# First full version of a three-layer CIN kernel in raw Bass: symmetric pair products, a product ring, ScalarE spreading, GpSimd pooling and a folded output projection

A Trainium2 kernel in raw Bass, reviewed for correctness before it was run.

## The reference

~~~python
import numpy as np
import jax
import jax.numpy as jnp
def _softmax(x, axis=-1):
    return jax.nn.softmax(x, axis=axis)
def _gelu(x):
    return jax.nn.gelu(x, approximate=True)
def _silu(x):
    return jax.nn.silu(x)
def _sigmoid(x):
    return jax.nn.sigmoid(x)
def _layernorm(x, axis=-1, eps=1e-05):
    m = jnp.mean(x, axis=axis, keepdims=True)
    v = jnp.var(x, axis=axis, keepdims=True)
    return (x - m) / jnp.sqrt(v + eps)
def _scatter_add(tgt, idx, src, axis=0):
    return tgt.at[idx].add(src)
def _segment_sum(src, seg, n):
    return jax.ops.segment_sum(src, seg, n)
kernel_name = 'mk_rec_standalone_d1_rec_r8_23d28b'
def setup_inputs(seed: int=0):
    np.random.seed(seed)
    _w = jnp.asarray
    def _rec_inputs():
        import jax
        import jax.numpy as jnp
        _rk = jax.random.key(seed)
        r_inputs = -0.000611745 + 1.00059 * jax.random.normal(jax.random.fold_in(_rk, 1), (2048, 39, 16), jnp.float32)
        return r_inputs
    r_inputs = _rec_inputs()
    def _L0_rec_setup():
        import jax, jax.numpy as jnp
        import numpy as np
        B, M, K = (512, 39, 16)
        CIN_LAYERS = [128, 128, 128]
        key = jax.random.key(seed)
        ks = jax.random.split(key, 8)
        inputs = jax.random.normal(ks[0], (B, M, K), jnp.float32)
        params = {}
        h = M
        for i, f in enumerate(CIN_LAYERS):
            params[f'W{i}'] = jax.random.normal(ks[1 + 2 * i], (h * M, f), jnp.float32) * 0.05
            params[f'b{i}'] = jnp.zeros((f,), jnp.float32)
            h = f // 2
        out_size = sum((f // 2 for f in CIN_LAYERS))
        params['W_lin'] = jax.random.normal(ks[7], (out_size, 1), jnp.float32) * 0.05
        return {'inputs': inputs, **params}
    _L0_rec_all = _L0_rec_setup()
    _L0_rec_in = {k: v for k, v in _L0_rec_all.items() if k in ('W0', 'b0', 'W1', 'b1', 'W2', 'b2', 'W_lin')}
    del _L0_rec_all
    return {'r_inputs': r_inputs, 'L0_rec_W0': _L0_rec_in['W0'], 'L0_rec_b0': _L0_rec_in['b0'], 'L0_rec_W1': _L0_rec_in['W1'], 'L0_rec_b1': _L0_rec_in['b1'], 'L0_rec_W2': _L0_rec_in['W2'], 'L0_rec_b2': _L0_rec_in['b2'], 'L0_rec_W_lin': _L0_rec_in['W_lin']}
def reference(r_inputs, L0_rec_W0, L0_rec_b0, L0_rec_W1, L0_rec_b1, L0_rec_W2, L0_rec_b2, L0_rec_W_lin):
    import jax
    import jax.numpy as jnp
    def _L0_rec_ref(inputs, W0, b0, W1, b1, W2, b2, W_lin):
        import jax, jax.numpy as jnp
        import numpy as np
        B, M, K = (512, 39, 16)
        CIN_LAYERS = [128, 128, 128]
        Ws = [W0, W1, W2]
        bs = [b0, b1, b2]
        x0 = inputs
        prev = inputs
        results = []
        for i, f in enumerate(CIN_LAYERS):
            h = prev.shape[1]
            Wr = Ws[i].reshape(h, M, f)
            z = jax.nn.relu(jnp.einsum('bhk,bmk,hmf->bfk', prev, x0, Wr) + bs[i][None, :, None])
            half = f // 2
            results.append(z[:, :half])
            prev = z[:, half:]
        pooled = jnp.sum(jnp.concatenate(results, axis=1), axis=-1)
        return pooled @ W_lin
    y = _L0_rec_ref(r_inputs, L0_rec_W0, L0_rec_b0, L0_rec_W1, L0_rec_b1, L0_rec_W2, L0_rec_b2, L0_rec_W_lin)
    return y
_drawn_inputs = setup_inputs
def setup_inputs(seed=0):
    import zlib
    import numpy as np
    out = dict(_drawn_inputs(seed))
    spreads = {'L0_rec_b0': (0.0, 0.1), 'L0_rec_b1': (0.0, 0.1), 'L0_rec_b2': (0.0, 0.458)}
    factors = {}
    for name, (base, spread) in spreads.items():
        noise = np.random.default_rng([zlib.crc32(name.encode()), seed]).standard_normal(out[name].shape)
        drawn = base * np.exp(spread * noise) if base else spread * noise
        out[name] = jnp.asarray(drawn.astype(out[name].dtype))
    for name, factor in factors.items():
        out[name] = (out[name] * factor).astype(out[name].dtype)
    return out
~~~

## The kernel

A first version; none has passed the check yet.

The kernel computes the whole three-layer compressed interaction network for 2048 samples in 32 blocks of 64 samples, with 16 × 64 columns per block. Layer 0 folds W0 with its mirror, so only 20 cyclic offsets of the 39 fields are multiplied. Layers 1 and 2 multiply two rotated copies of the previous features by broadcast field rows and feed the PE through an eight-slot ring. ScalarE applies bias and ReLU, GpSimd sums over the embedding columns, and a final ones-matmul reduces the weighted sums to the output, with hand-written semaphores overlapping the blocks.

~~~python
from contextlib import ExitStack
import concourse.bass as bass
from concourse import mybir
F32 = mybir.dt.float32
ALU = mybir.AluOpType
ACT = mybir.ActivationFunctionType
P = 128
QUAD = 32
BANK = 512
def cin_kernel(nc, x, w0, w0_mirror, w1, w2, b0, b1, b2, w_lin, out, dims):
    BATCH, M, K, F = dims
    HALF = F // 2
    NBLK = x.shape[0]
    NB = x.shape[2]
    BB = NB // K
    D = (M + 1) // 2
    DPC = P // M
    C0 = -(-D // DPC)
    ROWS0 = [min(DPC, D - DPC * c) * M for c in range(C0)]
    QPT = P // QUAD
    T = -(-M // QPT)
    ROWS = [min(QPT, M - QPT * t) * QUAD for t in range(T)]
    CH = 2 * T
    NH = NB // BANK
    RING = 8
    U = 2
    assert NH == 2 and 2 * CH % RING == 0 and NBLK % U == 0 and HALF == 2 * QUAD and M % 2 == 1
    STEPS = NBLK // U
    PAIR_LOADS = 2 * DPC
    SMALL = 7
    TREE = (NB // BB).bit_length() - 2 + (BANK // BB).bit_length() - 2
    assert BATCH == P // QUAD * BANK
    with ExitStack() as ctx:
        def sb(name, shape):
            return ctx.enter_context(nc.sbuf_tensor(name, shape, F32))
        def ps(name, shape):
            return ctx.enter_context(nc.psum_tensor(name, shape, F32))
        def sem(name):
            return ctx.enter_context(nc.semaphore(name))
        w0_sb = sb("w0_sb", [P, C0, F])
        w0m_sb = sb("w0m_sb", [P, C0, F])
        w1_sb = sb("w1_sb", [P, CH, F])
        w2_sb = sb("w2_sb", [P, CH, HALF])
        bias = sb("bias", [P, 3])
        wl_col = sb("wl_col", [P, 2])
        ones = sb("ones", [P, QUAD])
        x_rep = sb("x_rep", [P, NB])
        x_rot = sb("x_rot", [P, C0, NB])
        x_bc = sb("x_bc", [P, U, T, NB])
        prev = [[sb(f"prev{l}{a}", [P, NB]) for a in range(2)] for l in (1, 2)]
        prod = sb("prod", [P, RING, NB])
        res01 = sb("res01", [P, NB])
        res2 = sb("res2", [P, BANK])
        sum01 = sb("sum01", [P, BB])
        sum2 = sb("sum2", [P, BB])
        pool01 = sb("pool01", [P, BATCH])
        pool2 = sb("pool2", [P, BATCH])
        y_sb = sb("y_sb", [P, BANK])
        acc0 = ps("acc0", [P, NH, BANK])
        acc1 = ps("acc1", [P, NH, BANK])
        acc2 = ps("acc2", [P, BANK])
        acc_y = ps("acc_y", [P, BANK])
        w0_loaded = sem("w0_loaded")
        w0_cleared = sem("w0_cleared")
        w0_ready = sem("w0_ready")
        w1_loaded = sem("w1_loaded")
        w2_loaded = sem("w2_loaded")
        small_loaded = sem("small_loaded")
        ones_ready = sem("ones_ready")
        pairs_loaded = sem("pairs_loaded")
        bc_loaded = [sem(f"bc_loaded{u}") for u in range(U)]
        prod0_ready = sem("prod0_ready")
        prod_ready = sem("prod_ready")
        chunk_used = sem("chunk_used")
        acc0_full = sem("acc0_full")
        prev_ready = [sem(f"prev{l}_ready") for l in (1, 2)]
        res01_ready = sem("res01_ready")
        res2_ready = sem("res2_ready")
        tree = sem("tree")
        sum01_ready = sem("sum01_ready")
        sum2_ready = sem("sum2_ready")
        pooled = sem("pooled")
        y_ready = sem("y_ready")
        y_copied = sem("y_copied")
        y_stored = sem("y_stored")
        block = ctx.enter_context(nc.Block())
        @block.sync
        def _(sp):
            def load_pairs(i):
                for d in range(DPC):
                    rows = slice(M * d, M * d + M)
                    nc_d = (D - 1 - d) // DPC + 1
                    base = x[i, d:d + 1, :]
                    sp.dma_start(x_rep[rows, :], x[i, 0:M, :]).then_inc(pairs_loaded, 16)
                    src = bass.AP(tensor=base.tensor, offset=base.offset, ap=[[NB, M], [DPC * NB, nc_d], [1, NB]])
                    sp.dma_start(x_rot[rows, 0:nc_d, :], src).then_inc(pairs_loaded, 16)
            def load_bc(i, u):
                for q in range(QPT):
                    nt = (M - 1 - q) // QPT + 1
                    base = x[i, q:q + 1, :]
                    src = bass.AP(tensor=base.tensor, offset=base.offset, ap=[[0, QUAD], [QPT * NB, nt], [1, NB]])
                    sp.dma_start(x_bc[QUAD * q:QUAD * q + QUAD, u, 0:nt, :], src).then_inc(bc_loaded[u], 16)
            for c in range(C0):
                r = ROWS0[c]
                sp.dma_start(w0_sb[0:r, c, :], w0[DPC * M * c:DPC * M * c + r, :]).then_inc(w0_loaded, 16)
                lo = M if c == 0 else 0
                sp.dma_start(w0m_sb[lo:r, c, :],
                             w0_mirror[DPC * M * c + lo:DPC * M * c + r, :]).then_inc(w0_loaded, 16)
            load_pairs(0)
            sp.dma_start(bias[:, 0:1], b0).then_inc(small_loaded, 16)
            sp.dma_start(bias[:, 1:2], b1).then_inc(small_loaded, 16)
            for g in range(2):
                sp.dma_start(bias[HALF * g:HALF * g + HALF, 2:3], b2[0:HALF, :]).then_inc(small_loaded, 16)
                sp.dma_start(wl_col[HALF * g:HALF * g + HALF, 1:2],
                             w_lin[2 * HALF:3 * HALF, :]).then_inc(small_loaded, 16)
            sp.dma_start(wl_col[:, 0:1], w_lin[0:2 * HALF, :]).then_inc(small_loaded, 16)
            load_bc(0, 0)
            sp.dma_start(w1_sb[:], w1).then_inc(w1_loaded, 16)
            sp.wait_ge(acc0_full, 1)
            load_pairs(1)
            load_bc(1, 1)
            sp.dma_start(w2_sb[:], w2).then_inc(w2_loaded, 16)
            with sp.Fori(0, STEPS - 1) as j:
                for u in range(U):
                    i = j * U + u
                    sp.wait_ge(acc0_full, i + 2)
                    load_pairs(i + 2)
                    sp.wait_ge(prod_ready, i * (2 * CH) + 2 * CH)
                    load_bc(i + 2, u)
            sp.wait_ge(y_copied, 1)
            y_rows = y_sb[0:P - QUAD + 1:QUAD, :]
            sp.dma_start(out, y_rows).then_inc(y_stored, 16)
            sp.wait_ge(y_stored, 16)
        @block.vector
        def _(dve):
            def products0(i):
                dve.wait_ge(pairs_loaded, i * (16 * PAIR_LOADS) + 16 * PAIR_LOADS)
                for c in range(C0):
                    r = x_rot[0:ROWS0[c], c, :]
                    nc.vector.tensor_tensor(r, r, x_rep[0:ROWS0[c], :], ALU.mult).then_inc(prod0_ready, 1)
            def products(i, j, u, layer):
                if layer == 1:
                    dve.wait_ge(bc_loaded[u], j * (16 * QPT) + 16 * QPT)
                first = i * (2 * CH) + (layer - 1) * CH
                for c in range(CH):
                    a, t = divmod(c, T)
                    if t == 0:
                        dve.wait_ge(prev_ready[layer - 1], i * 2 + a + 1)
                    dve.wait_ge(chunk_used, first + c + 1)
                    k = ROWS[t]
                    nc.vector.tensor_tensor(prod[0:k, ((layer - 1) * CH + c) % RING, :], prev[layer - 1][a][0:k, :],
                                            x_bc[0:k, u, t, :], ALU.mult).then_inc(prod_ready, 1)
            nc.vector.memset(ones[:], 1.0).then_inc(ones_ready, 1)
            nc.vector.memset(w0m_sb[0:M, 0, :], 0.0).then_inc(w0_cleared, 1)
            dve.wait_ge(w0_cleared, 1)
            dve.wait_ge(w0_loaded, 2 * 16 * C0)
            for c in range(C0):
                r = ROWS0[c]
                nc.vector.tensor_tensor(w0_sb[0:r, c, :], w0_sb[0:r, c, :], w0m_sb[0:r, c, :],
                                        ALU.add).then_inc(w0_ready, 1)
            products0(0)
            with dve.Fori(0, STEPS - 1) as j:
                for u in range(U):
                    i = j * U + u
                    products(i, j, u, 1)
                    products0(i + 1)
                    products(i, j, u, 2)
            for u in range(U):
                i = (STEPS - 1) * U + u
                products(i, STEPS - 1, u, 1)
                if u < U - 1:
                    products0(i + 1)
                products(i, STEPS - 1, u, 2)
            dve.wait_ge(y_ready, 1)
            nc.vector.tensor_copy(y_sb[:], acc_y[:]).then_inc(y_copied, 1)
        @block.tensor
        def _(pe):
            def layer0(i, first=False):
                if not first:
                    pe.wait_ge(res01_ready, i * 2 - 1)
                for c in range(C0):
                    pe.wait_ge(prod0_ready, i * C0 + c + 1)
                    k = ROWS0[c]
                    for h in range(NH):
                        mm = nc.tensor.matmul(acc0[:, h, :], w0_sb[0:k, c, :],
                                              x_rot[0:k, c, BANK * h:BANK * h + BANK],
                                              start=(c == 0), stop=(c == C0 - 1))
                mm.then_inc(acc0_full, 1)
            def layer1(i):
                pe.wait_ge(res01_ready, i * 2)
                for c in range(CH):
                    pe.wait_ge(prod_ready, i * (2 * CH) + c + 1)
                    k = ROWS[c % T]
                    for h in range(NH):
                        mm = nc.tensor.matmul(acc1[:, h, :], w1_sb[0:k, c, :],
                                              prod[0:k, c % RING, BANK * h:BANK * h + BANK],
                                              start=(c == 0), stop=(c == CH - 1))
                    mm.then_inc(chunk_used, 1)
            def layer2(i):
                pe.wait_ge(res2_ready, i)
                for c in range(CH):
                    pe.wait_ge(prod_ready, i * (2 * CH) + CH + c + 1)
                    k = ROWS[c % T]
                    for h in range(NH):
                        mm = nc.tensor.matmul(acc2[HALF * h:HALF * h + HALF, :], w2_sb[0:k, c, :],
                                              prod[0:k, (CH + c) % RING, BANK * h:BANK * h + BANK],
                                              start=(c == 0), stop=(c == CH - 1))
                    mm.then_inc(chunk_used, 1)
            pe.sem_inc(chunk_used, RING)
            pe.wait_ge(w0_ready, C0)
            layer0(0, first=True)
            pe.wait_ge(w1_loaded, 16)
            pe.wait_ge(w2_loaded, 16)
            with pe.Fori(0, STEPS - 1) as j:
                for u in range(U):
                    i = j * U + u
                    layer1(i)
                    layer0(i + 1)
                    layer2(i)
            for u in range(U):
                i = (STEPS - 1) * U + u
                layer1(i)
                if u < U - 1:
                    layer0(i + 1)
                layer2(i)
            pe.wait_ge(ones_ready, 1)
            pe.wait_ge(pooled, 2 * NBLK)
            for g, pool in enumerate((pool01, pool2)):
                for q in range(P // QUAD):
                    mm = nc.tensor.matmul(acc_y[QUAD * q:QUAD * q + QUAD, :], ones[:],
                                          pool[:, BANK * q:BANK * q + BANK],
                                          start=(g == 0), stop=(g == 1))
            mm.then_inc(y_ready, 1)
        @block.scalar
        def _(act):
            def spread(dst, acc, layer):
                src = acc[HALF:P, :, :].rearrange("p h n -> p (h n)")
                for g in range(2):
                    op = nc.scalar.activation(dst[0][HALF * g:HALF * g + HALF, :], src, ACT.Relu,
                                              bias=bias[HALF:P, layer:layer + 1])
                op.then_inc(prev_ready[layer], 1)
                for q in range(QPT):
                    h = HALF + QUAD * ((q + 1) % 2)
                    op = nc.scalar.activation(dst[1][QUAD * q:QUAD * q + QUAD, :],
                                              acc[h:h + QUAD, :, :].rearrange("p h n -> p (h n)"), ACT.Relu,
                                              bias=bias[h:h + QUAD, layer:layer + 1])
                op.then_inc(prev_ready[layer], 1)
            def keep01(acc, layer):
                nc.scalar.activation(res01[HALF * layer:HALF * layer + HALF, :],
                                     acc[0:HALF, :, :].rearrange("p h n -> p (h n)"), ACT.Relu,
                                     bias=bias[0:HALF, layer:layer + 1]).then_inc(res01_ready, 1)
            def evacuate0(i):
                act.wait_ge(acc0_full, i + 1)
                spread(prev[0], acc0, 0)
                act.wait_ge(sum01_ready, i)
                keep01(acc0, 0)
            def evacuate1(i):
                act.wait_ge(chunk_used, i * (2 * CH) + RING + CH)
                spread(prev[1], acc1, 1)
                keep01(acc1, 1)
            def evacuate2(i):
                act.wait_ge(chunk_used, i * (2 * CH) + RING + 2 * CH)
                act.wait_ge(sum2_ready, i)
                nc.scalar.activation(res2[:], acc2[:], ACT.Relu, bias=bias[:, 2:3]).then_inc(res2_ready, 1)
            def weigh(i, pool, total, ready, g):
                act.wait_ge(ready, i + 1)
                act.wait_ge(small_loaded, 16 * SMALL)
                nc.scalar.activation(pool[:, bass.ds(i * BB, BB)], total[:], ACT.Copy,
                                     scale=wl_col[:, g:g + 1]).then_inc(pooled, 1)
            act.wait_ge(small_loaded, 16 * SMALL)
            evacuate0(0)
            with act.Fori(0, STEPS - 1) as j:
                for u in range(U):
                    i = j * U + u
                    evacuate1(i)
                    evacuate0(i + 1)
                    weigh(i, pool01, sum01, sum01_ready, 0)
                    evacuate2(i)
                    weigh(i, pool2, sum2, sum2_ready, 1)
            for u in range(U):
                i = (STEPS - 1) * U + u
                evacuate1(i)
                if u < U - 1:
                    evacuate0(i + 1)
                weigh(i, pool01, sum01, sum01_ready, 0)
                evacuate2(i)
                weigh(i, pool2, sum2, sum2_ready, 1)
        @block.gpsimd
        def _(pool):
            def channel_sum(buf, total, width, step, done):
                n = 0
                while width > 2 * BB:
                    width //= 2
                    nc.gpsimd.tensor_tensor(buf[:, 0:width], buf[:, 0:width], buf[:, width:2 * width],
                                            ALU.add).then_inc(tree, 1)
                    n += 1
                    pool.wait_ge(tree, step + n)
                nc.gpsimd.tensor_tensor(total[:], buf[:, 0:BB], buf[:, BB:2 * BB], ALU.add).then_inc(done, 1)
                return n
            with pool.Fori(0, NBLK) as i:
                pool.wait_ge(res01_ready, i * 2 + 2)
                n = channel_sum(res01, sum01, NB, i * TREE, sum01_ready)
                pool.wait_ge(res2_ready, i + 1)
                channel_sum(res2, sum2, BANK, i * TREE + n, sum2_ready)
def kernel(r_inputs, L0_rec_W0, L0_rec_b0, L0_rec_W1, L0_rec_b1, L0_rec_W2, L0_rec_b2, L0_rec_W_lin):
    import numpy as np
    import concourse.bacc as bacc
    from concourse.bass_utils import run_bass_kernel_spmd
    x, W0, W1, W2 = (np.asarray(a) for a in (r_inputs, L0_rec_W0, L0_rec_W1, L0_rec_W2))
    BATCH, M, K = x.shape
    F = W0.shape[1]
    H = F // 2
    BB = 1024 // K
    D = (M + 1) // 2
    xb = x.reshape(BATCH // BB, BB, M, K).transpose(0, 2, 3, 1).reshape(BATCH // BB, M, K * BB)
    xb = np.concatenate([xb, xb[:, 0:D - 1]], axis=1)
    d, i = np.divmod(np.arange(D * M), M)
    W0 = W0.reshape(M, M, F)
    w0, w0_mirror = W0[i, (i + d) % M], W0[(i + d) % M, i]
    T = -(-M // 4)
    a, t, q, r = np.meshgrid(np.arange(2), np.arange(T), np.arange(4), np.arange(32), indexing="ij")
    row = ((32 * ((q + a) % 2) + r) * M + np.minimum(4 * t + q, M - 1)).reshape(2 * T, 128)
    w1, w2 = W1[row].transpose(1, 0, 2), W2[row][:, :, 0:H].transpose(1, 0, 2)
    ins = {"x": xb, "w0": w0, "w0_mirror": w0_mirror, "w1": w1, "w2": w2,
           "b0": np.asarray(L0_rec_b0).reshape(F, 1), "b1": np.asarray(L0_rec_b1).reshape(F, 1),
           "b2": np.asarray(L0_rec_b2).reshape(F, 1), "w_lin": np.asarray(L0_rec_W_lin)}
    nc = bacc.Bacc("TRN2", target_bir_lowering=False, num_devices=1)
    arrays, args = {}, []
    for name, v in ins.items():
        arrays[name] = np.ascontiguousarray(v)
        args.append(nc.dram_tensor(name, v.shape, mybir.dt.from_np(v.dtype), kind="ExternalInput").ap())
    args.append(nc.dram_tensor("out", (4, BATCH // 4), F32, kind="ExternalOutput").ap())
    cin_kernel(nc, *args, (BATCH, M, K, F))
    r = run_bass_kernel_spmd(nc, [arrays], core_ids=[0])
    return r.results[0]["out"].reshape(BATCH, 1)
~~~

## The check

The check is the build for the chip, then a run in the instruction-level simulator with its race detector on. The run must end, and the outputs must be finite and agree with the reference within bounds. The ways it can end:

A. it passes
B. a data race: two accesses to the same memory (SBUF, PSUM or DRAM) that nothing orders, a PSUM bank conflict among them
C. a semaphore race: a wait that different increments can meet, or an increment or clear that is not ordered with a wait and can change what the wait sees
D. deadlock or hang: instructions wait on each other for ever, whether the build finds the cycle, the simulator stops, or the run times out
E. NaN or inf turns up in an output or on the way
F. wrong values: finite, but they differ from the reference by more than the check allows
G. a read of memory that was never written or still holds another tile's data, or an access out of bounds
H. the build refuses the kernel: no space, an operand or instruction that the hardware rules do not allow, or a check of the builder such as low-precision accumulation
I. the chip stops the program with an error

## The review, before the run

Sizes: D=20, DPC=3, C0=7, ROWS0=6×117 then 78, T=10, ROWS=9×128 then 96, CH=20, STEPS=16, SMALL=7, TREE=3+2=5.

**Space.** SBUF adds up to about 211.6 KB per partition, against about 208 KiB usable by the Trainium skill's SBUF page. That is tight but fits. PSUM takes 2+2+1+1 banks.

**x_rot and x_rep (single buffer).** `load_pairs(i + 2)` follows `sp.wait_ge(acc0_full, i + 2)`, so layer0(i+1) has finished. Its matmuls waited for all seven `prod0_ready` increments, so DVE has also finished with `x_rep`. Only one set of pair loads is in flight, and DVE waits for its full 96, so no partial count can satisfy the wait.

**x_bc.** Each half has its own semaphore. Reload waits for `prod_ready` ≥ 40(i+1), after both product layers of block i. The last wait is 15·64+64=1024, and 16 loads of 64 give exactly that.

**prod ring.** Global chunk n waits for `chunk_used` ≥ n+1. With the initial 8, that means chunk n−8 has been consumed. 40 mod 8 = 0, so slots agree on both engines across blocks.

**prev.** `prev[0]` is rewritten after `acc0_full` ≥ i+2. PE runs layer0(i+1) after layer1(i), which waited for every layer-1 product. `prev[1]` is rewritten after layer1(i+1), which follows layer2(i). Two increments per block match `i * 2 + a + 1`.

**PSUM.** `res01_ready` runs 1, 2, 3, … as evacuate0(0), evacuate1(0), evacuate0(1), and so on. Layer0(i+1) waits for 2i+1 and layer1(i) for 2i, so `acc0` and `acc1` are free by then. `acc2` is held by `res2_ready`. The two open groups in `acc2`, and the four in `acc_y`, lie in different quadrants. The skill's PSUM page makes the clearing by a first matmul local to bank × quadrant, so they do not disturb each other.

**res01, sum01, res2, sum2.** `keep01(acc0, 0)` waits for `sum01_ready` ≥ i, and the later `keep01(acc1, 1)` is covered by the same wait. GpSimd overwrites `sum01` for block i+1 after `res01_ready` ≥ 2i+4, which ScalarE raises after weigh(i). The in-place tree waits on `tree` after each add, with offsets 5i+1..5i+5. `sum2` and `res2` follow the same pattern.

**Same-engine hazards.** The `w0m_sb` memset is followed by `dve.wait_ge(w0_cleared, 1)` before it is read. The mirror DMA starts at partition 39, disjoint from the memset.

**Deadlock.** The first trip and the peeled tail run through in order. Layer0(31) needs pairs loaded at i=29, and `products0(i + 1)` is skipped only for the last block on all three engines. `pooled` reaches 64.

**Layouts.** Offset row (d,i) reads row i+d ≤ 57 of 58 padded rows. M is odd, so offsets 1..19 give each unordered pair once. The d=0 mirror is zero. In the spread copies, h = 32·((q+a)%2)+r matches `row` on the host. Chunk t=9 uses only 96 rows, so its clamped weights are never read. Columns are k·64+b, and halving sums k. `res2` carries eight k values in each partition half, and `b2` and the last 64 weights are duplicated to suit.

**Uninitialised reads.** Chunk 6 reads 78 loaded rows, and `acc_y` is written in all four quadrants before its copy.

**Numerics.** Everything is fp32. Symmetrising only reorders sums.

**Operand rules.** DVE inputs start at partition 0. ScalarE slices start at multiples of 32. Every matmul writes 512 columns within one bank.

Least trust goes to construction in the builder. `bass.AP(tensor=base.tensor, offset=base.offset, ...)` must carry a loop-dependent offset. `y_sb[0:P - QUAD + 1:QUAD, :]` asks a DMA for a partition step of 32, and there are many register-valued waits. The one-row partition step is a compute-engine rule, and the DMA steps partitions in its leading dimension only, so it should be accepted. Next comes reliance on in-order completion within ScalarE, for example weigh(i) before the later `res01_ready`. Its strict FIFO queue supports that.

Chances: A 0.69, B 0.07, C 0.02, D 0.03, E 0.01, F 0.05, G 0.02, H 0.10, I 0.01.

Forecast: A

## The result

The version passed the check.

## Why

The run shows only that the build, the race detector and the comparison all passed. No earlier try and no run with a part left out is shown. The slips below are read from the code and not run.

**The product ring and engine order.** DVE waits with `dve.wait_ge(chunk_used, first + c + 1)`, and PE starts the count with `pe.sem_inc(chunk_used, RING)`. Global chunk n therefore waits until chunk n−8 has been consumed, and 40 chunks per block keep the slots aligned. DVE runs layer-1 products, then `products0(i + 1)`, then layer-2 products. PE runs `layer1(i)`, `layer0(i + 1)`, `layer2(i)`.

If DVE placed `products0(i + 1)` after the layer-2 products, it would fill eight slots and wait on `chunk_used` at the ninth layer-2 chunk. PE would be earlier in its own order, in `layer0(i + 1)`, waiting on `prod0_ready`, which DVE raises only later. Neither could move.

**Start-up.** SP waits at `sp.wait_ge(acc0_full, 1)` and only afterwards loads `w2_sb`. PE runs `layer0(0, first=True)` before `pe.wait_ge(w2_loaded, 16)`. With these two PE lines swapped, PE would wait for a load that SP issues only after PE's layer 0.

**Single-buffered pairs.** `load_pairs(i + 2)` follows `sp.wait_ge(acc0_full, i + 2)`. PE has then finished reading `x_rot`, and its seven `prod0_ready` waits per block show that DVE has finished with `x_rep`. Six DMAs share `pairs_loaded`, but DVE waits for all 96 of the block and no later set is in flight. Waiting for `acc0_full` of i+1 would let the load overwrite live data.

**x_bc.** Reuse waits for `prod_ready` of 40i+40, after both product layers. Each half has its own semaphore: 16 loads of 64 make 1024, which is the last wait.

**PSUM.** `evacuate0(i)` raises `res01_ready` to 2i+1 and `evacuate1(i)` to 2i+2. `layer0(i+1)` waits for 2i+1, so ScalarE has left `acc0`; `layer1(i)` waits for 2i, so it has left `acc1`. A wait one lower in `layer0` would let PE write `acc0` while `keep01` may still be reading it. `layer1(i)` is held a second time by its first `prod_ready` wait: that product needs `prev_ready[0]` from `evacuate0(i)`, which ScalarE runs after `evacuate1(i-1)`. The interleaved groups in `acc2` and `acc_y` share a bank but not a quadrant, so one group's first matmul does not clear another's bits.

**Pooling.** The tree makes 3+2 intermediate adds per block, which matches `i * TREE` and `i * TREE + n`. `act.wait_ge(sum01_ready, i)` guards `res01` before it is rewritten. `sum01` is rewritten only after `res01_ready` reaches 2i+4, and ScalarE raises that after `weigh` for block i.

**Partly filled buffers.** Chunk 6 of `x_rot` has 78 valid rows and chunk 9 of `x_bc` has 96. `ROWS0[c]` and `ROWS[t]` limit both the DVE product and the matmul to those rows. Using 128 rows for the last chunk would read bytes never written.

**Layout.** Because M is odd, offsets 1 to 19 give each unordered pair once, and `memset(w0m_sb[0:M, 0, :], 0.0)` keeps the squares from being counted twice. The host's `32 * ((q + a) % 2) + r` matches the halves that `spread` writes.

**Space.** The tensors total 211,604 bytes per partition, about 1,200 below the limit of about 208 KiB.

The evidence does not settle how near the error came to its bound, nor how fast the kernel is.

## On a chip

No chip run is shown. Several increments stand for a group of instructions, as when `op.then_inc(prev_ready[layer], 1)` sits on the last of two or four activations; the strict FIFO queue stated for ScalarE supports this, but it was only simulated here. The six DMAs that share `pairs_loaded` meet the Trainium skill's DMA page, which says only the full count shows that all data has landed.

## The review in hindsight

The forecast was right. The deciding step was to count the semaphores of the reused buffers over the blocks and tie each buffer's reuse to a wait: 40 chunks against a ring of 8, `res01_ready` waits of 2i+1 and 2i, 1024 on each `bc_loaded`, and five tree steps per block. Following a chain of waits for `prev[0]`, here "PE runs layer0(i+1) after layer1(i)", was also needed, though `evacuate1(i)`'s wait on `chunk_used` gives another, since `prev_ready` guards only its reads and no semaphore of its own guards its rewriting.

One part was thin. "The first trip and the peeled tail run through in order" closes the deadlock question almost by assertion. The two places where engine order matters most, `products0(i + 1)` between the product layers and `layer0(0, first=True)` ahead of the `w2_loaded` wait, were not worked through, although the lines were there to do it.

Two of the builder doubts given least trust, the loop-dependent offset in `bass.AP` and the DMA source with a partition step of 32, were left as a likelihood. The pass settles both for this build and simulator.

## What to carry to other kernels

When a ring joins a producer engine and a consumer engine that also exchange other work, write both program orders side by side and check that a full ring cannot stop the producer before it issues an item that the consumer waits for earlier in its own order. For a buffer with no semaphore of its own, name the chain of waits that shows its last reader is done. When several DMAs share a semaphore, wait for the whole set's count and issue no later set before its issuer knows that this count has been reached. Limit every reader of a partly filled buffer to the rows that were written.
